# A change to a kernel

A Trainium2 kernel in raw Bass for eight cores. Each change is traced through the code before it is run; then its result is given, and at the end why.

## The inputs

From the reference program:

~~~python
kernel_name = 'mk_seq_preln_d1_jaxref_1024_aaff14'
def setup_inputs(seed: int = 0):
    np.random.seed(seed)
    _w = jnp.asarray
    def _L0_attn_setup():
        import jax, jax.numpy as jnp
        import numpy as np
        def _zoh_discretize(log_A, B_param, log_dt):
            dt = jnp.exp(log_dt)
            A = -jnp.exp(log_A)
            Abar = jnp.exp(A * dt)
            eps = 1e-06
            small = jnp.abs(A) < eps
            denom = jnp.where(small, jnp.ones_like(A), A)
            frac = (Abar - 1.0) / denom
            frac = jnp.where(small, dt, frac)
            Bbar = frac * B_param
            return (Abar, Bbar)
        key = jax.random.key(seed)
        ks = jax.random.split(key, 7)
        B, L, D, N = (4, 4096, 1024, 64)
        x = jax.random.normal(ks[0], (B, L, D), dtype=jnp.float32)
        W_in = jax.random.normal(ks[1], (N, D), dtype=jnp.float32) * (1.0 / np.sqrt(D))
        W_out = jax.random.normal(ks[2], (D, N), dtype=jnp.float32) * (1.0 / np.sqrt(N))
        log_A = jax.random.normal(ks[3], (N,), dtype=jnp.float32) * 0.02
        B_param = jax.random.normal(ks[4], (N,), dtype=jnp.float32) * 0.02
        C_param = jax.random.normal(ks[5], (N,), dtype=jnp.float32) * 0.02
        log_dt = jnp.float32(np.log(1.0))
        return {'x': x, 'W_in': W_in, 'W_out': W_out, 'log_A': log_A, 'B_param': B_param, 'C_param': C_param, 'log_dt': log_dt}
    _L0_attn_in = _L0_attn_setup()
    def _L0_ffn_setup():
        import jax, jax.numpy as jnp
        import numpy as np
        EMBED_DIM = 1024
        HIDDEN = 4 * EMBED_DIM
        BATCH, SEQ = (4, 4096)
        EPS = 1e-05
        def _quant_weight(w):
            s = jnp.clip(jnp.mean(jnp.abs(w)), EPS, None)
            wq = jnp.clip(jnp.round(w / s), -1.0, 1.0) * s
            return w + jax.lax.stop_gradient(wq - w)
        def _quant_act(x):
            scale = 127.0 / jnp.clip(jnp.max(jnp.abs(x), axis=-1, keepdims=True), EPS, None)
            xq = jnp.clip(jnp.round(x * scale), -128.0, 127.0) / scale
            return x + jax.lax.stop_gradient(xq - x)
        def _bitlinear(x, w):
            return jnp.einsum('bsi,oi->bso', _quant_act(x), _quant_weight(w))
        key = jax.random.key(seed)
        k1, k2, k3 = jax.random.split(key, 3)
        x = jax.random.normal(k1, (BATCH, SEQ, EMBED_DIM), dtype=jnp.float32)
        w1 = jax.random.normal(k2, (HIDDEN, EMBED_DIM), dtype=jnp.float32) * (1.0 / np.sqrt(EMBED_DIM))
        w2 = jax.random.normal(k3, (EMBED_DIM, HIDDEN), dtype=jnp.float32) * (1.0 / np.sqrt(HIDDEN))
        return {'x': x, 'w1': w1, 'w2': w2}
    _L0_ffn_in = _L0_ffn_setup()
    _d = {
        "L0_attn_x": _L0_attn_in["x"],
        "L0_attn_W_in": _L0_attn_in["W_in"],
        "L0_attn_W_out": _L0_attn_in["W_out"],
        "L0_attn_log_A": _L0_attn_in["log_A"],
        "L0_attn_B_param": _L0_attn_in["B_param"],
        "L0_attn_C_param": _L0_attn_in["C_param"],
        "L0_attn_log_dt": _L0_attn_in["log_dt"],
        "L0_ffn_w1": _L0_ffn_in["w1"],
        "L0_ffn_w2": _L0_ffn_in["w2"],
    }
    _x0 = _d["L0_attn_x"]
    _d["L0_attn_x"] = jax.random.normal(jax.random.fold_in(jax.random.key(seed), 1), (4, 8192, 1024), dtype=_x0.dtype)
    del _x0
    return _d
~~~

## The kernel

This version passes the check below. Parts that the changes do not touch are left out, as marked.

~~~python
import numpy as np
from contextlib import ExitStack
import concourse.bass as bass
import concourse.mybir as mybir
from concourse.bass_utils import run_bass_kernel_spmd
F32 = mybir.dt.float32
F16 = mybir.dt.float16
BF16 = mybir.dt.bfloat16
FP8 = mybir.dt.float8e4
AF = mybir.ActivationFunctionType
ALU = mybir.AluOpType
AX = mybir.AxisListType
B, L, D, N, H = 4, 8192, 1024, 64, 4096
NCORE = 8
FIRST, LATER = 33, 31
OWN = {False: FIRST, True: LATER}
RING = 17
NWT = 8
KB = 1024
EPS = 1e-5
MAGIC = 1536.0
TU = 2.0 ** -9
VE_TILES = {1: (0, 4, 5), 2: (0, 4)}
ORDER2 = (0, 1, 4, 2, 3, 5, 6, 7)
PAIR0 = 9
NX = 7
def build_nc():
    nc = bass.Bass("TRN2", target_bir_lowering=False)
    dr = {}
    for n, shp in [("xh", (FIRST, 128, D)), ("xo", (LATER, 128, D)),
# ... lines 31 to 33 left out
        dr[n] = nc.dram_tensor(n, list(shp), F32, kind="ExternalInput").ap()
    role_d = nc.dram_tensor("role", [1, 1], mybir.dt.int32, kind="ExternalInput").ap()
    out_d = nc.dram_tensor("out", [FIRST, 128, D], F32, kind="ExternalOutput").ap()
    def sb(name, cols, dt=F32, parts=128):
        return nc.alloc_sbuf_tensor(name, [parts, cols], dt).ap()
    BIG = sb("BIG", 200 * 256)
    VIEW = {dt: BIG.bitcast(dt) for dt in (F16, BF16, FP8)}
    VIEW[F32] = BIG
    SIZE = {F32: 4, F16: 2, BF16: 2, FP8: 1}
    def at(kb, cols, dt=F32, parts=128):
        o = kb * KB // SIZE[dt]
        return VIEW[dt][0:parts, o:o + cols]
# ... lines 46 to 48 left out
    t2g = [at(196, 4096, FP8)] + [at(4 * i, 4096, FP8) for i in range(7)]
    t2T = [t.rearrange("p (m d) -> p m d", m=4) for t in t2g]
    junk = t2g[0]
    ahead = at(144, 4096)
# ... lines 53 to 83 left out
    tb = [[a.rearrange("p (k n) -> p k n", k=4) for a in r] for r in tb_f]
    def k2T_of(c):
        return k2Te[c] if c < 2 else k2T[c % 2]
    def x_of(c):
        return xs[c % NX]
    def a2_of(c, n=1):
        return a2[:, (c + 3) % 4:(c + 3) % 4 + n]
    def two(t, c, n=1):
        return t[:, (c + 1) % 2:(c + 1) % 2 + n]
    def mv_of(c):
        return mvo[c] if c < 2 else mv[c % 2]
    def ve_of(c):
        return veo[c] if c < 2 else ve[c % 2]
    def inv_of(c):
        return invo[c] if c < 2 else inv[c % 2]
    def xb_of(c):
        return xbe[c] if c < 2 else x_of(c)
    def xn_of(c):
        return xne[c] if c < 2 else xns[c % 2]
    def xnT_of(c):
        return (xnTe[c] if c < 2 else xnTs[c % 2]).rearrange("p (k t) -> p k t", k=8)
    def h_of(c):
        return h[0] if c == 0 else h[(c + 1) % 2]
# ... lines 107 to 116 left out
    sm = sb("sm", 142)
    def s1(i, n=1):
        return sm[:, i:i + n]
    st = s1(0, 12).rearrange("p (a s) -> p a s", a=2)
    mv = [s1(12 + 2 * i, 2) for i in range(4)]
    ve = [s1(20 + i) for i in range(4)]
    inv = [s1(24 + i) for i in range(4)]
    nb1 = [s1(28 + i) for i in range(2)]
    mv2, ve2, inv2 = s1(30, 2), s1(32), s1(33)
    amx, cl, rr, q1 = [s1(34 + i) for i in range(4)]
    am4, sc2, am2, cl2, r2 = s1(99, 8), s1(42, 2), s1(108, 2), s1(110, 2), s1(112, 2)
    magic, nmagic = s1(107), s1(114)
    a1 = [s1(46 + i) for i in range(4)]
    a2 = s1(50, 4)
    cw, nhalf, s1o, s2o, wsum, sbuf_s = [s1(54 + i) for i in range(6)]
    dtc, mcol, g0, g1, h0 = [s1(60 + i) for i in range(5)]
    wab = s1(116, 18)
    mvo, veo, invo = [s1(134 + 2 * i, 2) for i in range(2)], [s1(138 + i) for i in range(2)], [s1(140 + i) for i in range(2)]
    st3 = s1(74, 12).rearrange("p (a s) -> p a s", a=2)
    wab2 = s1(86, 8)
    tu, rs = s1(95), s1(96)
    CN = ["expA", "Aneg", "lnab", "Abar", "am1", "mask", "d1", "den", "rden",
          "f0", "f1", "f3", "Bbar", "CB"]
    cblk = sb("cblk", len(CN), F32, 64)
    col = {n: cblk[:, i:i + 1] for i, n in enumerate(CN)}
    pw = nc.alloc_psum_tensor("pw", [128, 2048], F32).ap()
    pr = nc.alloc_psum_tensor("pr", [128, 512], F32).ap()
    pout, pout2 = pw[:, 0:1024], pw[:, 1024:2048]
    pm1 = [pw[:, 1024:1536], pw[:, 1536:2048], pr]
    pp = [pw[:, 0:512], pw[:, 1024:1536]]
    pq = [pw[:, 512:1024], pw[:, 1536:2048]]
    py = nc.alloc_psum_tensor("py", [128, 1024], F32).ap()
    pu = nc.alloc_psum_tensor("pu", [128, 512], F32).ap()
    ptot = pu[:, 256:257]
    pmean = pu[0:64, 264:265]
    SEMS = (["par", "winl", "wtl", "wol", "gp", "ea", "lnab", "abar", "zoh", "winT",
             "pve", "pinv", "pP", "pG", "h0", "tot1", "tot2", "thr1", "thr2",
             "abs1", "abs2", "pab", "sg1", "sg2", "q1", "q2", "ms", "u", "scan", "hb", "y", "x2",
             "ve1", "rstd", "inv1", "xn", "ve2", "inv2", "k1", "mm1", "gelu", "k2h", "k2", "mm2", "out"]
            + [f"xr{i}" for i in range(RING)] + [f"w{i}" for i in range(NWT)]
            + ["xe0", "xe1"] + [f"xl{i}" for i in range(2, NX)] + [f"xm{i}" for i in range(NX)] + [f"od{i}" for i in range(NX)]
            + [f"{n}{i}" for n in ("xT", "kT", "hT") for i in range(2)]
            + ["wp", "id", "pxn", "exn", "pk1", "ek1", "hs", "tsum", "t3", "ssum"]
            + [f"M{i}" for i in range(1, 8)] + ["sn1", "sn2", "sn3", "a11", "a12", "a22"]
            + ["g11", "g12", "g21", "g22"])
    with ExitStack() as ctx:
        S = {n: ctx.enter_context(nc.semaphore(n)) for n in SEMS}
        block = ctx.enter_context(nc.Block())
        def wait_xT(eng, c):
            if c < 2:
                eng.wait_ge(S["exn"], c + 1)
            else:
                eng.wait_ge(S[f"xT{c % 2}"], 16 * (c // 2))
        def wait_kT(eng, c):
            if c < 2:
                eng.wait_ge(S["ek1"], c + 1)
            else:
                eng.wait_ge(S[f"kT{c % 2}"], 16 * (c // 2))
        def wait_xb(eng, c, later):
            if c < 2:
                eng.wait_ge(S[f"xe{c}"], 32 if later else 16)
            else:
                eng.wait_ge(S[f"xl{c}" if c < NX else f"xm{c % NX}"], 16 * max(1, c // NX))
        def first_half(c):
            return xpl[c] if c < 2 else xr[c % RING]
        def wait_xh(eng, c):
            if c < 2:
                eng.wait_ge(S[f"xe{c}"], 16)
            else:
                eng.wait_ge(S[f"xr{c % RING}"], 16 * (c // RING + (1 if c % RING >= 2 else 0)))
        def hT_count(c):
            return 16 * (c // 2 + 1 + c % 2)
        def pairs(own):
            return (own - PAIR0) // 2
        def load_w1(sp, i, p):
            sp.dma_start(out=wtile[i][:, p * 1024:(p + 1) * 1024],
                         in_=dr["w1t"][i, p]).then_inc(S[f"w{i}"], 16)
        def sync_program(sp, later):
            own = OWN[later]
            if later:
                part = 8
                for c in range(2, FIRST):
# ... lines 199 to 201 left out
                    if c == 7:
                        sp.dma_start(out=win_f, in_=dr["win"][:, :]).then_inc(S["winl"], 16)
                    if c >= RING and c % 2:
                        load_w1(sp, part // 4, part % 4)
                        part += 1
# ... lines 207 to 209 left out
                for p in range(part, 4 * NWT):
                    if p == 24:
                        sp.wait_ge(S["pG"], RING + 4)
                    elif p == 28:
                        sp.wait_ge(S["pG"], RING + 8)
                    load_w1(sp, p // 4, p % 4)
# ... lines 216 to 226 left out
            def txn(c):
                sp.wait_ge(S["xn"], c + 1)
                if c >= 2:
                    sp.wait_ge(S["u"], c - 1)
                sp.dma_start_transpose(out=xnT_of(c), in_=xn_of(c)).then_inc(S[f"xT{c % 2}"], 16)
            def tk1(c):
                sp.wait_ge(S["k1"], c + 1)
                if c == 2:
                    sp.wait_ge(S["hT1"], 32)
                if c < PAIR0 + 2:
                    sp.wait_ge(S["mm1"], 8 * (c - 1))
                else:
                    sp.wait_ge(S["M4"], 4 * ((c - PAIR0) // 2))
                sp.dma_start_transpose(out=k1Th[c % 2], in_=k1s[c % 2]).then_inc(S[f"kT{c % 2}"], 16)
            def tk2(c):
                sp.wait_ge(S["k2"], c + 1)
                if c == 0:
                    sp.wait_ge(S["k2h"], 2)
                elif c == 1:
                    sp.wait_ge(S["hT0"], 16)
                    for i in range(2):
# ... lines 248 to 250 left out
                else:
                    sp.wait_ge(S["mm2"], c - 1)
                sp.dma_start_transpose(out=k2T_of(c), in_=k2b[c % 2]).then_inc(S[f"hT{c % 2}"], 16)
            def load(c):
                if c < NX:
                    sp.wait_ge(S["q2"], {2: 2, 3: 5, 4: 5, 5: 7, 6: 7}[c])
                    sp.dma_start(out=x_of(c), in_=dr["xo" if later else "xh"][c]).then_inc(S[f"xl{c}"], 16)
                elif c < own:
                    sp.wait_ge(S[f"od{c % NX}"], 16 * (c // NX))
                    sp.dma_start(out=x_of(c), in_=dr["xo" if later else "xh"][c]).then_inc(S[f"xm{c % NX}"], 16)
            tk2(0)
            tk2(1)
# ... lines 263 to 307 left out
        def _(sp):
            sp.dma_start(out=pcol, in_=dr["pcol"][:, :]).then_inc(S["par"], 16)
            sp.dma_start(out=prow, in_=dr["prow"][:, :]).then_inc(S["par"], 16)
            for c in range(2):
                sp.dma_start(out=xpl[c], in_=dr["xh"][c]).then_inc(S[f"xe{c}"], 16)
            sp.dma_start(out=winT_f, in_=dr["winT"][:, :]).then_inc(S["wtl"], 16)
            sp.dma_start(out=wout_f, in_=dr["woutT"][:, :]).then_inc(S["wol"], 16)
            for p in range(8):
                load_w1(sp, p // 4, p % 4)
            role = sp.value_load(role_d[0:1, 0:1])
            with sp.If(role == 1):
                sync_program(sp, True)
            with sp.Else():
                sync_program(sp, False)
        def gpsimd_program(g, later):
            own = OWN[later]
            if later:
                for c in range(FIRST):
                    g.wait_ge(S["pve"], c + 1)
                    if c >= 4:
                        g.wait_ge(S["pP"], c - 3)
                    g.tensor_tensor(inv[c % 4], ve[c % 4], nhalf, ALU.pow).then_inc(S["pinv"], 1)
            def inv1(c):
                g.wait_ge(S["ve1"], c + 1)
                if c >= 2:
                    g.wait_ge(S["xn"], c - 1)
                g.tensor_tensor(inv_of(c), ve_of(c), nhalf, ALU.pow).then_inc(S["rstd"], 1)
                g.wait_ge(S["rstd"], c + 1)
                g.tensor_scalar(nb1[c % 2], mv_of(c)[:, 0:1], inv_of(c), -1.0, op0=ALU.mult,
                                op1=ALU.mult).then_inc(S["inv1"], 1)
            def inv2_(c):
                g.wait_ge(S["ve2"], c + 1)
                if c >= 1:
                    g.wait_ge(S["k1"], c)
                g.tensor_tensor(inv2, ve2, nhalf, ALU.pow).then_inc(S["inv2"], 1)
            def store(c):
                g.wait_ge(S["out"], c + 1)
                g.dma_start(out=out_d[c], in_=x_of(c)).then_inc(S[f"od{c % NX}"], 16)
            inv1(0)
            inv1(1)
            inv2_(0)
            inv2_(1)
            inv1(2)
            inv1(3)
            inv2_(2)
            inv1(4)
            inv2_(3)
            store(0)
            inv1(5)
            store(1)
            inv1(6)
            inv2_(4)
            inv2_(5)
            for b in range(4, 7):
                store(b - 2)
                inv1(b + 3)
                inv2_(b + 2)
            store(5)
            inv1(10)
            inv2_(9)
            inv1(11)
            inv2_(10)
            for q in range(pairs(own)):
                c0, c1 = PAIR0 + 2 * q, PAIR0 + 2 * q + 1
                store(c1 - 4)
                if c1 + 2 < own:
                    inv1(c1 + 2)
                if c0 + 4 < own:
                    inv1(c0 + 4)
                if c0 + 2 < own:
                    inv2_(c0 + 2)
                if c1 + 2 < own:
                    inv2_(c1 + 2)
                store(c0 - 2)
            for c in range(own - 3, own):
                store(c)
            for i in range(NX):
                g.wait_ge(S[f"od{i}"], 16 * len(range(i, own, NX)))
        @block.gpsimd
        def _(g):
            g.iota(pos, pattern=[[-128, FIRST]], base=FIRST * 128 - 1, channel_multiplier=-1,
                   allow_small_or_imprecise_dtypes=True)
            g.memset(ones, 1.0)
            g.memset(nhalf, -0.5)
            g.memset(tu, TU)
            g.memset(magic, MAGIC)
            g.memset(nmagic, -MAGIC)
            g.memset(wab, 0.0)
            g.iota(ident_f, pattern=[[-1, 128]], base=0, channel_multiplier=1,
                   allow_small_or_imprecise_dtypes=True)
            g.drain().then_inc(S["gp"], 1)
            role = g.value_load(role_d[0:1, 0:1])
            with g.If(role == 1):
                gpsimd_program(g, True)
            with g.Else():
                gpsimd_program(g, False)
        def scalar_program(s, later):
            own = OWN[later]
            s.wait_ge(S["par"], 32)
            s.activation(dtc, pcol[:, 3:4], AF.Exp, bias=0.0, scale=1.0)
            s.activation(col["expA"], pcol[0:64, 0:1], AF.Exp, bias=0.0, scale=1.0)
            if later:
                s.activation(expA_r, prow, AF.Exp, bias=0.0, scale=1.0)
            s.drain().then_inc(S["ea"], 1)
            s.wait_ge(S["lnab"], 1)
            s.wait_ge(S["gp"], 1)
            s.activation(col["Abar"], col["lnab"], AF.Exp, bias=0.0, scale=1.0)
            s.drain().then_inc(S["abar"], 1)
            def absum(src, col, sem):
                s.activation(junk[:, 0:src.shape[1]], src, AF.Abs, bias=0.0, scale=1.0,
                             accum_out=col, saturate=False)
                s.drain().then_inc(S[sem], 1)
            def absum1(w, part=4096):
                s.wait_ge(S[f"w{w}"], 64)
                i = 4 * w if w < 3 else 9 + w
                absum(wtile[w][:, 0:part], wab[:, i:i + 1], "abs1")
            def absum1q(i):
                s.wait_ge(S[f"w{i // 4}"], 64)
                absum(wtile[i // 4][:, i % 4 * 1024:(i % 4 + 1) * 1024], wab[:, i:i + 1], "abs1")
            def absum2(w):
                s.wait_ge(S[f"w{w}"], 80)
                absum(wtile[w], wab2[:, w:w + 1], "abs2")
            def absum2_ahead():
                s.wait_ge(S["wp"], 16)
                absum(ahead, wab2[:, 7:8], "abs2")
            if later:
                for c in range(FIRST):
                    s.activation(ech[c % 2], lnab_r, AF.Exp, bias=0.0, scale=pos[:, c:c + 1])
                    s.drain()
                    s.wait_ge(S["pinv"], c + 1)
                    if c >= 2:
                        s.wait_ge(S["pG"], c - 1)
                    s.activation(pch[c % 2], ech[c % 2], AF.Copy, bias=0.0,
                                 scale=inv[c % 4]).then_inc(S["pP"], 1)
                    if 4 <= c < 28 and c % 2 == 0:
                        absum1q((c - 4) // 2)
            def floor_clip(which, w):
                s.activation(wtile[w], wtile[w], AF.Relu, bias=tu, scale=cw)
                s.drain().then_inc(S[f"sg{which}"], 1)
            def gelu(c, gi):
                G = 8 * c + gi
                s.wait_ge(S["mm1"], G + 1)
                if gi == 0:
                    if c == 0:
                        s.wait_ge(S["k1"], 2)
                        s.wait_ge(S["ek1"], 2)
                    elif c == 2:
                        s.wait_ge(S["q2"], 6)
                    else:
                        s.wait_ge(S["k2h"], 1 if c == 1 else c - 1)
                        if c == 3:
                            s.wait_ge(S["hT1"], 32)
                s.activation(h_of(c)[:, gi * 512:(gi + 1) * 512], pm1[G % 3], AF.Gelu,
                             bias=0.0, scale=a1[c % 4]).then_inc(S["gelu"], 1)
            def xnorm(c):
                s.wait_ge(S["inv1"], c + 1)
                wait_xb(s, c, later)
                if c < 2:
                    if later:
                        s.wait_ge(S["pG"], 29)
                else:
                    s.wait_ge(S["q2"], 4)
                    if c >= 4:
                        s.wait_ge(S[f"xT{c % 2}"], 16 * (c // 2 - 1))
                s.activation(xn_of(c), xb_of(c), AF.Identity, bias=nb1[c % 2],
                             scale=inv_of(c)).then_inc(S["xn"], 1)
            def hbf(c):
                s.wait_ge(S["scan"], c + 1)
                if c >= 2:
                    s.wait_ge(S["y"], c - 1)
                s.copy(hb_s[c % 2], h_s[c % 2]).then_inc(S["hb"], 1)
            def k1evict(c):
                s.wait_ge(S["pk1"], c + 1)
                s.copy(k1T[c], (pout2 if c else pout).rearrange("p (k t) -> p k t", k=8)).then_inc(S["ek1"], 1)
            s.activation(s1(97), nhalf, AF.Gelu, bias=0.0, scale=1.0)
            if not later:
                absum1(0)
# ... lines 485 to 501 left out
                absum1(3)
                absum1(4)
                k1evict(0)
                absum1(5)
                absum1(6)
                k1evict(1)
            absum1(7, 2048)
            s.wait_ge(S["thr1"], 1)
            floor_clip(1, 1)
            floor_clip(1, 2)
            floor_clip(1, 3)
            gelu(0, 0)
            gelu(0, 1)
            absum2_ahead()
            floor_clip(1, 6)
            gelu(0, 2)
            gelu(0, 3)
            floor_clip(1, 7)
            for gi in range(4, 8):
                gelu(0, gi)
            absum2(0)
            for gi in range(3):
                gelu(1, gi)
            absum2(1)
            for gi in range(3, 6):
                gelu(1, gi)
            absum2(2)
            gelu(1, 6)
            gelu(1, 7)
            absum2(5)
            absum2(6)
            s.wait_ge(S["thr2"], 1)
            for w in (1, 2, 3, 5, 6):
                floor_clip(2, w)
            xnorm(2)
            floor_clip(2, 7)
            hbf(2)
            xnorm(3)
            def k2scaled(c):
                s.wait_ge(S["hs"], c - 2)
                s.wait_ge(S[f"hT{c % 2}"], hT_count(c - 2))
                s.activation(k2h[c % 2], h_of(c), AF.Identity, bias=magic,
                             scale=two(sc2, c)).then_inc(S["k2h"], 1)
            def k2int(c):
                s.wait_ge(S["k2h"], c + 1)
                s.activation(k2b[c % 2], k2h[c % 2], AF.Identity, bias=nmagic,
                             scale=1.0).then_inc(S["k2"], 1)
            def k2round(c):
                k2scaled(c)
                k2int(c)
            hbf(3)
            xnorm(4)
            for gi in range(6):
                gelu(2, gi)
            xnorm(5)
            gelu(2, 6)
            gelu(2, 7)
            for gi in range(3):
                gelu(3, gi)
            hbf(4)
            gelu(3, 3)
            gelu(3, 4)
            gelu(3, 5)
            hbf(5)
            gelu(3, 6)
            gelu(3, 7)
            xnorm(6)
            k2round(3)
# ... lines 570 to 594 left out
            def part(c, j, d):
                return h_of(c)[:, j * 1024 + d * 512:j * 1024 + (d + 1) * 512]
            def keep(g, src, dst, made, sem):
                s.wait_ge(S[made], g + 1)
                s.copy(dst, src).then_inc(S[sem], 1)
            def gelu_in(g, c, j, d, added, sem):
                s.wait_ge(S[added], g + 1)
                s.activation(part(c, j, d), part(c, j, d), AF.Gelu, bias=0.0,
                             scale=a1[c % 4]).then_inc(S[sem], 1)
            for q in range(pairs(own)):
                c0, c1 = PAIR0 + 2 * q, PAIR0 + 2 * q + 1
                def sn1(j):
                    keep(4 * q + j, pp[j % 2], part(c0, j, 0), "M1", "sn1")
                def sn2(j):
                    keep(4 * q + j, pp[j % 2], part(c0, j, 1), "M6", "sn2")
                def sn3(j):
                    keep(4 * q + j, pp[j % 2], part(c1, j, 1), "M7", "sn3")
                def g11(j):
                    gelu_in(4 * q + j, c0, j, 0, "a11", "g11")
                def g12(j):
                    gelu_in(4 * q + j, c0, j, 1, "a12", "g12")
                def g22(j):
                    gelu_in(4 * q + j, c1, j, 1, "a22", "g22")
                def g21(j):
                    s.wait_ge(S["M4"], 4 * q + j + 1)
                    s.activation(part(c1, j, 0), pp[j % 2], AF.Gelu, bias=0.0,
                                 scale=a1[c1 % 4]).then_inc(S["g21"], 1)
# ... lines 622 to 662 left out
        def _(s):
            role = s.value_load(role_d[0:1, 0:1])
            with s.If(role == 1):
                scalar_program(s, True)
            with s.Else():
                scalar_program(s, False)
        def vector_program(v, later):
            own = OWN[later]
            D_ = v.drain
# ... lines 672 to 683 left out
            def token_stats(c):
                wait_xh(v, c)
                xx = first_half(c)
                v.bn_stats(st[:, 0, :], xx[:, 0:512])
                v.bn_stats(st[:, 1, :], xx[:, 512:1024]); D_()
                if c >= 4:
                    v.wait_ge(S["pG"], c - 3)
                v.bn_aggr(mv[c % 4], st); D_()
                v.tensor_scalar(ve[c % 4], mv[c % 4][:, 1:2], EPS, None,
                                op0=ALU.add).then_inc(S["pve"], 1)
            if later:
                token_stats(0)
                token_stats(1)
            v.wait_ge(S["abar"], 1)
            v.tensor_scalar(abt, ones[0:64, :], col["Abar"], None, op0=ALU.mult)
            v.tensor_scalar(col["am1"], col["Abar"], -1.0, None, op0=ALU.add)
            v.tensor_scalar(col["mask"], col["expA"], 1e-6, None, op0=ALU.is_lt); D_()
            v.tensor_tensor(col["d1"], col["mask"], col["Aneg"], ALU.mult)
            v.tensor_scalar(col["f1"], col["mask"], dtc[0:64, 0:1], None, op0=ALU.mult); D_()
            v.tensor_tensor(col["d1"], col["Aneg"], col["d1"], ALU.subtract); D_()
            v.tensor_tensor(col["den"], col["d1"], col["mask"], ALU.add); D_()
            v.reciprocal(col["rden"], col["den"]); D_()
            v.tensor_tensor(col["f0"], col["am1"], col["rden"], ALU.mult); D_()
            v.tensor_tensor(col["f3"], col["mask"], col["f0"], ALU.mult); D_()
            v.tensor_tensor(col["f3"], col["f0"], col["f3"], ALU.subtract); D_()
            v.tensor_tensor(col["f3"], col["f3"], col["f1"], ALU.add); D_()
            v.tensor_tensor(col["Bbar"], col["f3"], pcol[0:64, 1:2], ALU.mult); D_()
            v.tensor_tensor(col["CB"], col["Bbar"], pcol[0:64, 2:3], ALU.mult)
# ... lines 712 to 719 left out
            def stats(c):
                wait_xb(v, c, later)
                x = xb_of(c)
                v.bn_stats(st[:, 0, :], x[:, 0:512])
                v.bn_stats(st[:, 1, :], x[:, 512:1024]); D_()
                if c >= 2:
                    v.wait_ge(S["inv1"], c - 1)
                v.bn_aggr(mv_of(c), st); D_()
                v.tensor_scalar(ve_of(c), mv_of(c)[:, 1:2], EPS, None,
                                op0=ALU.add).then_inc(S["ve1"], 1)
            def scan(c):
                v.wait_ge(S["u"], c + 1)
                if c >= 2:
                    v.wait_ge(S["hb"], c - 1)
                ini = h0[0:64, :] if c == 0 else h_s[(c - 1) % 2][:, 127:128]
                v.tensor_tensor_scan(h_s[c % 2], abt, pu[0:64, 0:128], ini,
                                     op0=ALU.mult, op1=ALU.add)
                D_().then_inc(S["scan"], 1)
            def mix(c):
                addy(c)
                requant(c)
            def addy(c):
                v.wait_ge(S["y"], c + 1)
                v.tensor_tensor(x_of(c), xb_of(c), py, ALU.add)
                D_().then_inc(S["x2"], 1)
            def requant(c):
                xx = x_of(c)
                xc, k1h, k1b = (xce, k1he, k1be[c]) if c < 2 else (xcs, k1s[c % 2], k1s[c % 2])
                v.bn_stats(st3[:, 0, :], xx[:, 0:512])
                v.bn_stats(st3[:, 1, :], xx[:, 512:1024]); D_()
                v.bn_aggr(mv2, st3); D_()
                if c >= 1:
                    v.wait_ge(S["inv2"], c)
                v.tensor_scalar(ve2, mv2[:, 1:2], EPS, None, op0=ALU.add).then_inc(S["ve2"], 1)
                if c > PAIR0 + 2:
                    v.wait_ge(S["M4"], 4 * ((c - PAIR0) // 2))
# ... lines 756 to 766 left out
                if c >= 4:
                    v.wait_ge(S[f"kT{c % 2}"], 16 * (c // 2 - 1))
                v.tensor_scalar(k1h, xc, q1, MAGIC, op0=ALU.mult, op1=ALU.add); D_()
                v.tensor_scalar(k1b, k1h, -MAGIC, None, op0=ALU.add)
                D_().then_inc(S["k1"], 1)
            def hmax(c, j):
                if c < PAIR0:
                    v.wait_ge(S["gelu"], 8 * c + 2 * j + 2)
                else:
                    done = 4 * ((c - PAIR0) // 2) + j + 1
                    v.wait_ge(S["g11" if c % 2 else "g21"], done)
                    v.wait_ge(S["g12" if c % 2 else "g22"], done)
                v.tensor_reduce(am4[:, 4 * ((c + 1) % 2) + j:4 * ((c + 1) % 2) + j + 1],
                                h_of(c)[:, j * 1024:(j + 1) * 1024], AX.X,
                                ALU.max, apply_absolute_value=True)
            def hscale(c, n=1):
# ... lines 783 to 789 left out
                if c >= 2:
                    v.tensor_scalar(a2_of(c, n), f, s2o, None, op0=ALU.mult)
                else:
                    v.tensor_copy(a2_of(c, n), f)
                D_()
                if c < 3:
# ... lines 796 to 798 left out
            def hquant(c):
                hscale(c)
                if c == 1:
                    for i in range(2):
                        v.tensor_scalar(k2h1[i], h_of(1)[:, 2048 * i:2048 * i + 2048], two(sc2, 1), MAGIC,
                                        op0=ALU.mult, op1=ALU.add); D_()
                    D_().then_inc(S["k2h"], 1)
                    for i in range(2):
                        v.tensor_scalar(k2b1[i], k2h1[i], -MAGIC, None, op0=ALU.add)
                    D_().then_inc(S["k2"], 1)
                    return
                if c == 2:
                    v.wait_ge(S["mm2"], 2)
                v.tensor_scalar(k2h[c % 2], h_of(c), two(sc2, c), MAGIC, op0=ALU.mult, op1=ALU.add)
                D_().then_inc(S["k2h"], 1)
                v.tensor_scalar(k2b[c % 2], k2h[c % 2], -MAGIC, None,
                                op0=ALU.add)
                D_().then_inc(S["k2"], 1)
            def fin(c):
                v.wait_ge(S["mm2"], c + 1)
                po = pout if c < PAIR0 - 2 or c % 2 else pout2
                v.scalar_tensor_tensor(x_of(c), po, a2_of(c), x_of(c),
                                       op0=ALU.mult, op1=ALU.add).then_inc(S["out"], 1)
            def absum(w, lo, hi, dst, loaded):
                v.wait_ge(S[f"w{w}"], loaded)
                v.tensor_reduce(dst, wtile[w][:, lo:hi], AX.X, ALU.add, apply_absolute_value=True)
            def threshold(which, wa, so):
                D_()
                v.tensor_reduce(wsum, wa, AX.X, ALU.add)
                D_().then_inc(S["ms"], 1)
                v.wait_ge(S[f"tot{which}"], 1)
                v.tensor_scalar(sbuf_s, ptot, 1.0 / (H * D), EPS, op0=ALU.mult, op1=ALU.max); D_()
                v.reciprocal(rs, sbuf_s); D_()
                v.tensor_scalar(cw, rs, TU, None, op0=ALU.mult)
                D_().then_inc(S[f"thr{which}"], 1)
                v.tensor_scalar(so, sbuf_s, 1.0 / (127.0 * TU), None, op0=ALU.mult)
            def ternary(which, w, dst):
                D_()
                if w in VE_TILES[which]:
                    v.tensor_scalar(wtile[w], wtile[w], cw, TU, op0=ALU.mult, op1=ALU.min); D_()
                    if which == 1 and w == 4:
                        v.wait_ge(S["abs2"], 1)
                    v.tensor_scalar(dst[w], wtile[w], -TU, None, op0=ALU.max,
                                    saturate=False).then_inc(S[f"q{which}"], 1)
                else:
                    v.wait_ge(S[f"sg{which}"], w - sum(i < w for i in VE_TILES[which]) + 1)
                    v.tensor_scalar(dst[w], wtile[w], 2 * TU, -TU, op0=ALU.min, op1=ALU.add,
                                    saturate=False).then_inc(S[f"q{which}"], 1)
            def xevict(c):
                v.wait_ge(S["pxn"], c + 1)
                v.tensor_copy(xnT_of(c), (pout2 if c else pout).rearrange("p (k t) -> p k t",
                                                                         k=8)).then_inc(S["exn"], 1)
            stats(0)
            stats(1)
            if later:
# ... lines 854 to 859 left out
                v.scalar_tensor_tensor(gscr[:, 512:1024], py[0:64, 512:1024], mcol[0:64, :],
                                       win_f[:, 512:1024], op0=ALU.subtract, op1=ALU.mult,
                                       accum_out=g1[0:64, :]); D_()
                v.tensor_tensor(h0[0:64, :], g0[0:64, :], g1[0:64, :], ALU.add)
            else:
                v.memset(h0[0:64, :], 0.0)
            D_().then_inc(S["h0"], 1)
            xevict(0)
            xevict(1)
            scan(0)
            scan(1)
            mix(0)
            mix(1)
            absum(7, 2048, 4096, wab[:, 17:18], 64)
            v.wait_ge(S["abs1"], 17 if later else 8)
            threshold(1, wab, s1o)
            D_()
            for c in range(2):
                v.tensor_scalar(a1[c], a1[c], s1o, None, op0=ALU.mult)
            D_()
            for w in range(8):
                ternary(1, w, t1g)
            for j in range(4):
                hmax(0, j)
            hquant(0)
            absum(3, 0, 4096, wab2[:, 3:4], 80)
            absum(4, 0, 4096, wab2[:, 4:5], 80)
            for j in range(4):
                hmax(1, j)
            hquant(1)
            v.wait_ge(S["abs2"], 6)
            threshold(2, wab2, s2o)
            D_()
            for c in range(2):
                v.tensor_scalar(a2_of(c), a2_of(c), s2o, None, op0=ALU.mult)
            for i, w in enumerate(ORDER2):
                ternary(2, w, t2g)
                if i == 4:
                    stats(2)
            scan(2)
            fin(0)
            stats(3)
            mix(2)
            scan(3)
            stats(4)
            mix(3)
            def wdiff(j, i):
                b11, b21 = t1g[2 * j][:, 0:2048], t1g[2 * j][:, 2048:4096]
                b12, b22 = t1g[2 * j + 1][:, 0:2048], t1g[2 * j + 1][:, 2048:4096]
                D_()
                if i == 0:
                    v.tensor_tensor(tb_f[j][0], b12, b11, ALU.subtract, saturate=False)
                elif i == 1:
                    v.tensor_tensor(tb_f[j][1], b22, tb_f[j][0], ALU.subtract, saturate=False)
                else:
                    v.tensor_tensor(tb_f[j][2], b21, tb_f[j][1], ALU.subtract,
                                    saturate=False).then_inc(S["tsum"], 1)
            def wdiff3(j):
                b12, b22 = t1g[2 * j + 1][:, 0:2048], t1g[2 * j + 1][:, 2048:4096]
                v.wait_ge(S["mm1"], 8 * (PAIR0 - 1) + 2 * j + 2)
                D_()
                v.tensor_tensor(b12, b22, b12, ALU.subtract, saturate=False).then_inc(S["t3"], 1)
            def xsums(q):
                c0 = PAIR0 + 2 * q
                a1x = [k1Th[1][:, 4 * i:4 * i + 4, :] for i in range(2)]
                a2x = [k1Th[0][:, 4 * i:4 * i + 4, :] for i in range(2)]
                wait_kT(v, c0)
                wait_kT(v, c0 + 1)
                v.tensor_tensor(sa[0], a2x[0], a2x[1], ALU.add)
                D_().then_inc(S["ssum"], 1)
                v.tensor_tensor(sa[1], sa[0], a1x[0], ALU.subtract)
                D_().then_inc(S["ssum"], 1)
                v.tensor_tensor(sa[2], a1x[0], a2x[0], ALU.subtract).then_inc(S["ssum"], 1)
                v.tensor_tensor(sa[3], a1x[1], sa[1], ALU.subtract).then_inc(S["ssum"], 1)
            def addto(g, c, j, d, src, made, kept, sem):
                o = h_of(c)[:, j * 1024 + d * 512:j * 1024 + (d + 1) * 512]
                v.wait_ge(S[made], g + 1)
                v.wait_ge(S[kept], g + 1)
                v.tensor_tensor(o, src, o, ALU.add).then_inc(S[sem], 1)
            stats(5)
            hmax(2, 0)
# ... lines 941 to 947 left out
            hquant(2)
            fin(1)
            stats(6)
            hmax(3, 0)
# ... lines 952 to 959 left out
            for b in range(4, 7):
                fin(b - 2)
                stats(b + 3)
                hmax(b, 0)
# ... lines 964 to 972 left out
                wdiff(b - 3, 2)
            fin(5)
            stats(10)
            hmax(7, 0)
# ... lines 977 to 992 left out
            for q in range(pairs(own)):
                c0, c1 = PAIR0 + 2 * q, PAIR0 + 2 * q + 1
                def add11(j):
                    addto(4 * q + j, c0, j, 0, pr, "M2", "sn1", "a11")
                def add22(j):
                    addto(4 * q + j, c1, j, 1, pq[j % 2], "M5", "sn3", "a22")
                def add12(j):
                    addto(4 * q + j, c0, j, 1, pq[j % 2], "M3", "sn2", "a12")
                nxt = (c0 + 2, c1 + 2)
                fin(c1 - 4)
                add11(0)
                if q == 0:
# ... lines 1005 to 1012 left out
                if c1 + 2 < own:
                    stats(c1 + 2)
                add22(1)
                add11(2)
                hmax(c1, 0)
                add12(1)
                add22(2)
                hmax(c0, 0)
                add11(3)
                if c0 + 4 < own:
                    stats(c0 + 4)
                add12(2)
                hmax(c1, 1)
                add22(3)
                if nxt[1] < own:
                    scan(nxt[1])
                if nxt[0] < own:
                    addy(nxt[0])
                hmax(c0, 1)
                hmax(c1, 2)
                add12(3)
                hmax(c0, 2)
                hmax(c1, 3)
                hmax(c0, 3)
                hscale(c0, 2)
                if nxt[0] < own:
                    requant(nxt[0])
                if nxt[1] < own:
                    mix(nxt[1])
                fin(c0 - 2)
                if c1 + 2 < own:
                    xsums(q + 1)
            for c in range(own - 3, own):
                fin(c)
        @block.vector
        def _(v):
            role = v.value_load(role_d[0:1, 0:1])
            with v.If(role == 1):
                vector_program(v, True)
            with v.Else():
                vector_program(v, False)
        def tensor_program(t, later):
            own = OWN[later]
            t.wait_ge(S["gp"], 1)
            if later:
                for c in range(FIRST):
                    t.wait_ge(S["pP"], c + 1)
                    wait_xh(t, c)
                    xx = first_half(c)
                    a, z = c == 0, c == FIRST - 1
                    t.matmul(py[0:64, 0:512], pch[c % 2], xx[:, 0:512], start=a, stop=z)
                    t.matmul(py[0:64, 512:1024], pch[c % 2], xx[:, 512:1024], start=a, stop=z)
                    t.matmul(pmean, pch[c % 2], mv[c % 4][:, 0:1], start=a,
                             stop=z).then_inc(S["pG"], 1)
            def total(which):
                t.wait_ge(S["ms"], which)
                t.matmul(ptot, ones, wsum, start=True, stop=True).then_inc(S[f"tot{which}"], 1)
            def mm1(c, lo=0, hi=8):
                if lo == 0:
                    wait_kT(t, c)
                for gi in range(lo, hi):
                    G = 8 * c + gi
                    if c == 0:
                        t.wait_ge(S["q1"], gi + 1)
                    if G >= 3:
                        t.wait_ge(S["gelu"], G - 2)
                    for k in range(8):
                        m = t.matmul(pm1[G % 3], (k1T if c < 2 else k1Th)[c % 2][:, k, :], t1T[gi][:, k, :],
                                     start=(k == 0), stop=(k == 7))
                    m.then_inc(S["mm1"], 1)
            def mmu(c):
                wait_xT(t, c)
                if c == 0:
                    t.wait_ge(S["winT"], 1)
                else:
                    t.wait_ge(S["scan"], c)
                xt = xnT_of(c)
                for k in range(8):
                    m = t.matmul(pu[0:64, 0:128], winT[:, k * 64:(k + 1) * 64], xt[:, k, :],
                                 start=(k == 0), stop=(k == 7))
                m.then_inc(S["u"], 1)
            def mmy(c):
                t.wait_ge(S["hb"], c + 1)
                if c >= 1:
                    t.wait_ge(S["x2"], c)
                else:
                    t.wait_ge(S["h0"], 1)
                t.matmul(py[:, 0:512], hb_s[c % 2], woct[:, 0:512], start=True, stop=True)
                t.matmul(py[:, 512:1024], hb_s[c % 2], woct[:, 512:1024], start=True,
                         stop=True).then_inc(S["y"], 1)
            def mm2(c, lo=0, hi=32):
                po = pout if c < PAIR0 - 2 or c % 2 else pout2
                period = (c - PAIR0) // 2 + 1
                bank = 3 if c % 2 else 4
                if lo == 0:
                    t.wait_ge(S[f"hT{c % 2}"], hT_count(c))
                    if c >= PAIR0 - 2 and period < pairs(own):
                        t.wait_ge(S["g21"], 4 * period + bank)
                        t.wait_ge(S["a12"], 4 * period + bank)
                    elif c >= PAIR0 - 2:
                        t.wait_ge(S["out"], c - 1)
                    elif c >= 1:
                        t.wait_ge(S["out"], c)
                for n in range(lo, hi):
                    if c == 0 and n % 4 == 0:
                        t.wait_ge(S["q2"], n // 4 + 1)
                    w = ORDER2[n // 4]
                    for d in range(2):
                        i = t.matmul(po[:, d * 512:(d + 1) * 512], k2T_of(c)[:, 4 * w + n % 4, :],
                                     t2T[w][:, n % 4, d * 512:(d + 1) * 512],
                                     start=(n == 0), stop=(n == 31))
                if hi == 32:
                    i.then_inc(S["mm2"], 1)
            def turn(src, dst, sem):
                for k in range(8):
                    m = t.matmul(dst[:, k * 128:(k + 1) * 128], src[:, k * 128:(k + 1) * 128], ident,
                                 start=True, stop=True)
                m.then_inc(S[sem], 1)
            t.wait_ge(S["id"], 1)
            t.wait_ge(S["xn"], 1)
            turn(xn_of(0), pout, "pxn")
            t.wait_ge(S["xn"], 2)
            turn(xn_of(1), pout2, "pxn")
            mmu(0)
            mmu(1)
            mmy(0)
            mmy(1)
            t.wait_ge(S["k1"], 1)
            turn(k1be[0], pout, "pk1")
            t.wait_ge(S["k1"], 2)
            turn(k1be[1], pout2, "pk1")
            total(1)
            t.wait_ge(S["ek1"], 2)
            mm1(0)
            mm1(1)
            total(2)
            mm2(0, 0, 24)
            mmu(2)
            mm2(0, 24, 32)
            mmy(2)
            mm2(1, 0, 24)
            mmu(3)
            mm2(1, 24, 32)
            mmy(3)
            mm1(2)
            mmu(4)
            mm1(3, 0, 4)
            mmy(4)
            mmu(5)
            mm1(3, 4, 8)
            mm2(2, 0, 16)
            mmy(5)
            mm2(2, 16, 32)
            mmu(6)
            for b in range(4, 7):
                mm1(b, 0, 4)
                mmy(b + 2)
                mm1(b, 4, 8)
                mmu(b + 3)
                mm2(b - 1)
            mm1(7, 0, 4)
            mmy(9)
            mm1(7, 4, 8)
            mmu(10)
            mm1(8, 0, 4)
            mmy(10)
            mm1(8, 4, 8)
            mm2(6)
            def prod(bank, a, w, start, sem):
                for k in range(4):
                    m = t.matmul(bank, a[:, k, :], w[:, k, :], start=start and k == 0,
                                 stop=k == 3, skip_group_check=not start)
                m.then_inc(S[sem], 1)
            for q in range(pairs(own)):
                c0, c1 = PAIR0 + 2 * q, PAIR0 + 2 * q + 1
                a11, a12 = k1Th[1][:, 0:4, :], k1Th[1][:, 4:8, :]
                a22 = k1Th[0][:, 4:8, :]
                def m1(j):
                    if j == 0:
                        wait_kT(t, c0)
                        t.wait_ge(S["out"], PAIR0 - 2 if q == 0 else c0 - 3)
                    elif j == 1 and q == 0:
                        t.wait_ge(S["gelu"], 8 * PAIR0)
                    elif j == 1:
                        t.wait_ge(S["out"], c1 - 3)
                    else:
                        t.wait_ge(S["g21"], 4 * q + j - 1)
                    prod(pp[j % 2], a11, t1T[2 * j][:, 0:4, :], True, "M1")
                def m5(j):
                    t.wait_ge(S["ssum"], 4 * q + 1)
                    t.wait_ge(S["tsum"], j + 1)
                    if j >= 2:
                        t.wait_ge(S["a12"], 4 * q + j - 1)
                    prod(pq[j % 2], sa[0], tb[j][0], True, "M5")
                def m2(j):
                    if q == 0 and j == 0:
                        t.wait_ge(S["gelu"], 8 * PAIR0)
                    else:
                        t.wait_ge(S["a11"], 4 * q + j)
                    prod(pr, a12, t1T[2 * j][:, 4:8, :], True, "M2")
                def m6(j):
                    t.wait_ge(S["ssum"], 4 * q + 2)
                    t.wait_ge(S["sn1"], 4 * q + j + 1)
                    prod(pp[j % 2], sa[1], tb[j][1], False, "M6")
                def m7(j):
                    t.wait_ge(S["ssum"], 4 * q + 3)
                    t.wait_ge(S["t3"], j + 1)
                    t.wait_ge(S["sn2"], 4 * q + j + 1)
                    prod(pp[j % 2], sa[2], t1T[2 * j + 1][:, 0:4, :], False, "M7")
                def m3(j):
                    t.wait_ge(S["ssum"], 4 * q + 4)
                    t.wait_ge(S["a22"], 4 * q + j + 1)
                    prod(pq[j % 2], sa[3], t1T[2 * j + 1][:, 4:8, :], False, "M3")
                def m4(j):
                    t.wait_ge(S["sn3"], 4 * q + j + 1)
                    prod(pp[j % 2], a22, tb[j][2], False, "M4")
# ... lines 1229 to 1233 left out
                m6(0)
                m1(1)
                m5(1)
                m7(0)
                if nxt[0] < own:
                    mmu(nxt[0])
                m2(1)
                m6(1)
                m4(0)
                m3(0)
                m7(1)
                for j in (2, 3):
                    m1(j)
                    m5(j)
                    m2(j)
                    m6(j)
                    m4(j - 1)
                    m3(j - 1)
                    m7(j)
                    if j == 2 and nxt[0] < own:
                        mmy(nxt[0])
                if nxt[1] < own:
                    mmu(nxt[1])
                mm2(late, 0, 4)
                m4(3)
                m3(3)
                mm2(late, 4, 16)
                if nxt[1] < own:
                    mmy(nxt[1])
                mm2(late, 16, 32)
                mm2(c1 - 2)
            mm2(own - 2)
            mm2(own - 1)
        @block.tensor
        def _(t):
            role = t.value_load(role_d[0:1, 0:1])
            with t.If(role == 1):
                tensor_program(t, True)
            with t.Else():
                tensor_program(t, False)
    return nc
def kernel(**inputs):
    def f32(a):
        return np.ascontiguousarray(np.asarray(a, np.float32))
    xs = f32(inputs["L0_attn_x"]).reshape(B, L // 128, 128, D)
    w1 = f32(inputs["L0_ffn_w1"])
    w2 = f32(inputs["L0_ffn_w2"])
    w1t = np.ascontiguousarray(w1.reshape(8, 512, 8, 128).transpose(0, 3, 2, 1).reshape(NWT, 128, 4, 1024)
                               .transpose(0, 2, 1, 3))
    w2t = np.ascontiguousarray(w2.reshape(1024, 8, 4, 128).transpose(1, 3, 2, 0).reshape(NWT, 128, 4, 1024)
                               .transpose(0, 2, 1, 3))
    win = f32(inputs["L0_attn_W_in"])
    winT = np.ascontiguousarray(win.reshape(N, 8, 128).transpose(2, 1, 0)).reshape(128, 8 * N)
    woutT = np.ascontiguousarray(f32(inputs["L0_attn_W_out"]).T)
    logA = f32(inputs["L0_attn_log_A"])
    Bp = f32(inputs["L0_attn_B_param"])
    Cp = f32(inputs["L0_attn_C_param"])
    logdt = f32(inputs["L0_attn_log_dt"]).reshape(())
    prow = np.ascontiguousarray(np.broadcast_to(logA[None, :], (128, N)))
    nc = build_nc()
    in_maps = []
    for i in range(NCORE):
        later = i % 2
        pcol = np.zeros((128, 8), np.float32)
        pcol[0:N, 0] = logA
# ... lines 1299 to 1313 left out
~~~

## The check

Each version is built for the chip and then run in the instruction-level simulator with its race detector on. The run must end, and the outputs must be finite and agree with the reference within bounds. A version can fail by a data race, a semaphore race, a deadlock, NaN or inf, wrong values, a read of memory that it has not written, or a refusal by the build. The simulator fills memory that was never written with NaN and refuses most reads of bytes that still belong to an earlier tile. The race detector takes semaphore waits and drains, with what follows from them, as order. Queue order serves between TensorE's matmuls and transposes, except in the row-tile case below; on another engine it does not order a compute instruction's write after an earlier compute instruction's read, whatever the distance. It also counts as data races, when nothing orders them, two engines on one PSUM bank and 32-partition quadrant, reads included; two matmuls from different row tiles of one tiling mode into one bank and quadrant; and two Pool instructions in which different Q7 cores both read or both write the same 16 partitions, the cores being counted from each operand's start partition. A wait on an engine's compute instruction covers its earlier compute instructions. Most reads of SBUF or PSUM bytes last written under another tensor's name are refused, padding included.

## Change 1, to the kernel above

~~~diff
--- before.py
+++ after.py
@@ -347,6 +347,8 @@
             inv1(1)
             inv2_(0)
             inv2_(1)
+            g.wait_ge(S["thr2"], 1)
+            g.tensor_tensor(s1(98), tu, nhalf, ALU.pow)
             inv1(2)
             inv1(3)
             inv2_(2)
@@ -379,10 +381,15 @@
                 if c1 + 2 < own:
                     inv2_(c1 + 2)
                 store(c0 - 2)
-            for c in range(own - 3, own):
+            for c in range(own - 3, own - 1):
                 store(c)
+            for d in range(2):
+                g.wait_ge(S["out"], own + d)
+                g.dma_start(out=out_d[own - 1, :, d * 512:(d + 1) * 512],
+                            in_=x_of(own - 1)[:, d * 512:(d + 1) * 512]).then_inc(
+                                S[f"od{(own - 1) % NX}"], 16)
             for i in range(NX):
-                g.wait_ge(S[f"od{i}"], 16 * len(range(i, own, NX)))
+                g.wait_ge(S[f"od{i}"], 16 * (len(range(i, own, NX)) + (i == (own - 1) % NX)))
         @block.gpsimd
         def _(g):
             g.iota(pos, pattern=[[-128, FIRST]], base=FIRST * 128 - 1, channel_multiplier=-1,
@@ -439,8 +446,10 @@
                         s.wait_ge(S["pG"], c - 1)
                     s.activation(pch[c % 2], ech[c % 2], AF.Copy, bias=0.0,
                                  scale=inv[c % 4]).then_inc(S["pP"], 1)
-                    if 4 <= c < 28 and c % 2 == 0:
+                    if 4 <= c < 20 and c % 2 == 0:
                         absum1q((c - 4) // 2)
+                    elif c >= 26 and c % 2 == 0:
+                        absum1q((c - 10) // 2)
             def floor_clip(which, w):
                 s.activation(wtile[w], wtile[w], AF.Relu, bias=tu, scale=cw)
                 s.drain().then_inc(S[f"sg{which}"], 1)
@@ -531,10 +540,9 @@
             absum2(5)
             absum2(6)
             s.wait_ge(S["thr2"], 1)
-            for w in (1, 2, 3, 5, 6):
+            for w in (1, 2, 3, 5, 6, 7):
                 floor_clip(2, w)
             xnorm(2)
-            floor_clip(2, 7)
             hbf(2)
             xnorm(3)
             def k2scaled(c):
@@ -896,8 +904,8 @@
                 ternary(2, w, t2g)
                 if i == 4:
                     stats(2)
+            fin(0)
             scan(2)
-            fin(0)
             stats(3)
             mix(2)
             scan(3)
@@ -1042,8 +1050,14 @@
                 fin(c0 - 2)
                 if c1 + 2 < own:
                     xsums(q + 1)
-            for c in range(own - 3, own):
+            for c in range(own - 3, own - 1):
                 fin(c)
+            po = pout if (own - 1) % 2 else pout2
+            for d in range(2):
+                half = x_of(own - 1)[:, d * 512:(d + 1) * 512]
+                v.wait_ge(S["mm2"], own + d)
+                v.scalar_tensor_tensor(half, po[:, d * 512:(d + 1) * 512], a2_of(own - 1), half,
+                                       op0=ALU.mult, op1=ALU.add).then_inc(S["out"], 1)
         @block.vector
         def _(v):
             role = v.value_load(role_d[0:1, 0:1])
@@ -1146,13 +1160,13 @@
             mm1(0)
             mm1(1)
             total(2)
-            mm2(0, 0, 24)
+            mm2(0)
             mmu(2)
-            mm2(0, 24, 32)
+            mm2(1, 0, 4)
             mmy(2)
-            mm2(1, 0, 24)
+            mm2(1, 4, 28)
             mmu(3)
-            mm2(1, 24, 32)
+            mm2(1, 28, 32)
             mmy(3)
             mm1(2)
             mmu(4)
@@ -1263,7 +1277,15 @@
                 mm2(late, 16, 32)
                 mm2(c1 - 2)
             mm2(own - 2)
-            mm2(own - 1)
+            t.wait_ge(S[f"hT{(own - 1) % 2}"], hT_count(own - 1))
+            t.wait_ge(S["out"], own - 2)
+            po = pout if (own - 1) % 2 else pout2
+            for d in range(2):
+                for n in range(32):
+                    i = t.matmul(po[:, d * 512:(d + 1) * 512], k2T_of(own - 1)[:, n, :],
+                                 t2T[n // 4][:, n % 4, d * 512:(d + 1) * 512],
+                                 start=(n == 0), stop=(n == 31))
+                i.then_inc(S["mm2"], 1)
         @block.tensor
         def _(t):
             role = t.value_load(role_d[0:1, 0:1])
~~~

### Trace

1. The diff in order.
 - Pool: after `inv2_(1)`, a wait on `thr2` and a `pow` into `s1(98)`.
 - Pool: the last store becomes two half stores, waiting on `out` at own and own+1; the final `od` wait gains 16 for one slot.
 - Scalar: the `absum1q` calls 8 to 11 move to c = 26, 28, 30, 32.
 - Scalar: `floor_clip(2, 7)` moves ahead of `xnorm(2)`; buffer `wtile[7]`, semaphore `sg2`.
 - Vector: `fin(0)` moves ahead of `scan(2)`.
 - Vector: the last `fin` is split by 512 columns, on `mm2` at own and own+1.
 - Tensor: `mm2(0)` is no longer split; `mm2(1)` is cut at 4 and 28, around `mmy(2)` and `mmu(3)`.
 - Tensor: the last `mm2` is rewritten with d outermost and two increments.

2. Is the Pool `pow` legal, and can its wait hang? Column 98 lies between the scalar warm-up column `s1(97)` and `am4 = s1(99, 8)`; no printed line uses it. `tu` and `nhalf` were set on Pool before `g.drain()`. The value is (2^-9)^-0.5, about 22.6, and finite. All operands are SBUF, 128 partitions from 0, so each core keeps its own partitions. `thr2` comes from `threshold(2, ...)`, which needs nothing from Pool beyond the second `k1`, and that follows `inv2_(1)`. `inv1(2)` would wait for `stats(2)` anyway, which vector issues after `thr2`. This closes.

3. Do the final counts agree? For own = 33, fins 0 to 31 bring `out` to 32 and the halves make 33 and 34; Pool waits 33, then 34. `mm2` likewise reaches 32 before the last product, then 33 and 34, and vector waits 33 and 34. Slot 32 % 7 = 4 has stores 4, 11, 18, 25, 32, so 5 plus 1 gives 96, which is the new wait. For own = 31, slot 30 % 7 = 2 has 2, 9, 16, 23, 30, again 6 stores. The last `load` on such a slot waits for 64, before either half store can exist. The counts close.

4. Can the split last product collide in PSUM? own-1 is 32 or 30, even, so `po` is `pout2`, columns 1024 to 2047 of `pw`. Half 0 is one bank and half 1 the next. The Trainium skill's PSUM page makes a bank 512 fp32, so vector reads one bank while TensorE writes the other. The old wait for c = own-1 was `out >= c - 1`, since period 12 is not below 12 pairs (for own = 31, 11 against 11); that equals own-2, the new wait. It covers `fin(own-3)`, the last reader of `pout2`. The weight index is `n` with `t2T[n // 4][:, n % 4, ...]`, the same pairing in another order; each bank opens with `n == 0`. The first half's DMA reads columns 0 to 511 while vector writes 512 to 1023. No overlap remains.

5. Are the sums complete? c = 4, 6, ..., 18 gives i = 0 to 7; c = 26, 28, 30, 32 gives 8 to 11. Twelve in all, plus w = 3 to 7, makes the 17 that vector awaits. Calls 8 to 11 wait `w2 >= 64`; those pieces are loaded at sync c = 17, 19, 21, 23, before scalar needs them. Writers of `wtile[2]` need `thr1`, which needs all 17. `junk` writes are separated by `s.drain()`. Closed, apart from ring waits left out of `sync_program`, which this delay only makes easier.

6. Does the new start-up order deadlock? `mm2(0)` waits for `q2` up to 8. Its ternaries need `sg2` up to 7 - 2 + 1 = 6, supplied by six floor clips that no longer stand behind `xnorm(2)`. `fin(0)` then gives `out` = 1. `mmu(2)` needs `xT0` at 16 and `scan` at 2. `mm2(1, 0, 4)` needs `hT1` at 32 and `out` at 1. `scan(2)` gets `u` = 3, `hbf(2)` follows, then `mmy(2)`. `mmu(3)` needs `stats(3)` and `xnorm(3)`, neither of which needs `mm2(1)` complete. `mm2(1)` stays in `pout`; `pu` and `py` are other banks. No cycle appears.

7. What orders the in-place write of `floor_clip(2, 7)` after the reload of `wtile[7]`? The clip itself is `s.activation(wtile[w], wtile[w], AF.Relu, bias=tu, scale=cw)` with no wait. The reload must exist: tile 7's sum comes from `ahead`, and `ternary(1, 4)` waits `abs2 >= 1` before writing `dst[4]`, which points to `ahead` being overwritten. A second load into `wtile[7]` can start only after `ternary(1, 7)` has read it, so after the eighth `q1`. The issuing lines are left out of `sync_program`.

8. Which printed waits reach that load before the new position? Scalar: `wp >= 16`, then `w0`, `w1`, `w2`, `w5`, `w6` at 80, then `thr2`. Vector before `thr2`: `w3` and `w4` at 80, `abs2 >= 6`, `gelu`, `tot2`. Tensor before `total(2)`: `q1`, `gelu`, `ms` and the k1 waits. None is `w7 >= 80`. The neighbouring loads do not help: the Trainium skill's DMA page says two DMAs on one engine or queue are not ordered, and only the full completion count shows that data has landed.

9. What stood there before? The clip followed `xnorm(2)`, which waits `inv1 >= 3`, `xl2 >= 16` and `q2 >= 4`. `inv1` at 3 needs `stats(2)`, which also waits `xl2`. `xl2` is raised by a sync DMA issued after the weight loads, so a sync wait for tile 7 before `load(2)` would reach scalar through it. That sync wait would be in left-out lines and cannot be confirmed. Of the printed chains, this is the only one bringing a later sync event to scalar before the old position, and the move takes it away. The other five clips have `w1`, `w2`, `w5`, `w6` from scalar's own waits and `w3` through vector's absum and `thr2`. Tile 7 alone has nothing.

10. Weighing: the halves, counts, banks and start-up order hold. The weak place is `floor_clip(2, 7)`: a read and write of `wtile[7]` with no printed order after the DMA that refills it. In time the load probably lands well before `thr2`, so values may be right, but a race detector asks for order. The forecast is a data race on `wtile[7]`, with doubt because the issuing lines are unseen.

Verdict before the run: it fails with a data race (chance of passing: 42 in 100).

### Result

The version failed with a data race.

~~~text
RaceCondition: Single-core race (core 0)
READ(BIG) without proper synchronization with prior op WRITE(BIG) that updates w7 to 80, but this READ only waited on w7 >= 64. The prior op is SDMA packets on HWDGE queue of SP (qSPDynamicHW) engines 0,1,2,3,4,5,6,7,8,9,10,11,12,13,14,15 (#46 on engine 0).
Prior Instruction I-531 :  SP DMACopy out=[dt.float32@BIG_set+28672:[[51200, 128], [1024, 4], [1, 1024]]] in=[dt.float32@w2t_set+3670016:[[1024, 128], [131072, 4], [1, 1024]]] queue=qSPDynamicHW mode=Copy oob_is_err=True cce_op=AluOpType.bypass single_packet=False ant_dge_precooked=True  update:S[w7]+=16
Current Instruction I-3217 : ACT Activation out=[dt.float32@BIG_set+28672:[[51200, 128], [1, 4096]]] in=[dt.float32@BIG_set+28672:[[51200, 128], [1, 4096]], dt.float32@sm_set+95:[[142, 128], [1, 1]], dt.float32@sm_set+54:[[142, 128], [1, 1]], 0] func=ActivationFunctionType.Relu 
~~~

## Trying a fix

Steps 7 to 9 found this fault: I-531 is the reload of `wtile[7]` that brings `w7` to 80, and I-3217 is the moved `floor_clip(2, 7)`, ordered only after `w7 >= 64`. The repair can supply scalar's wait for 80, directly before that clip.

~~~diff
--- before.py
+++ after.py
@@ -541,6 +541,8 @@
             absum2(6)
             s.wait_ge(S["thr2"], 1)
-            for w in (1, 2, 3, 5, 6, 7):
+            for w in (1, 2, 3, 5, 6):
                 floor_clip(2, w)
+            s.wait_ge(S["w7"], 80)
+            floor_clip(2, 7)
             xnorm(2)
             hbf(2)
~~~

The count 80 is four first-layer pieces and the one reload, so the clip then follows the landed data, and `ternary(2, 7)` follows the clip through `sg2`. The risk is a cycle if the unseen sync lines hold the reload behind `xn` or `k2`. The old order likely reached scalar through `xl2`, which makes a cycle unlikely. A hidden second race elsewhere remains possible. Chance of passing: 87 in 100.

The patched version passed the check.

The run confirms that a scalar wait for the full 80 closes the race and that the wait causes no deadlock in the simulator; the patched version was not run on a chip. It cures the fault and keeps the new clip order; all it gives up is that the clip and `xnorm(2)` behind it may be held for the reload. The forecast's `xl2` path was a guess at left-out lines. No second place needs mending.

## Why change 1 failed

What decides the case is the rule on the Trainium skill's DMA page: data has landed only at the full count. Before the change the clip may have been covered through `xl2` and `inv1`. A chip has no order here either: a late load could leave stale or unclipped weights, though timing may usually hide it.

The trace in hindsight. The forecast was right, and by the right cause: steps 7 and 8 decided it. The cover that step 9 supposes fits the result, but its sync wait rests on left-out lines and stays unconfirmed. Step 10's doubt, whether unseen issuing lines give an order, is settled by the message. The patched version keeps the Pool `pow`, the split last product and stores, the moved sums and the new start-up order, and it passed, so the conclusions of steps 2 to 6 are borne out together in the simulator, though no run tested one alone.

To carry over. When an in-place operation on a reloaded buffer is moved earlier past other calls, list which wait on its own queue or chain carries the reload's full semaphore count, and check that one still precedes it.
